# A change to a kernel

A Trainium2 kernel in raw Bass. Each change is traced through the code before it is run; then its result is given, and at the end why.

## The inputs

From the reference program:

~~~python
kernel_name = 'mk_adj_resnorm_d2_adj_512_050c91'
_drawn_inputs = setup_inputs
def setup_inputs(seed: int = 0):
    np.random.seed(seed)
    _w = jnp.asarray
    def _rec_inputs():
        import jax
        import jax.numpy as jnp
        _gk = jax.random.key(seed)
        x = -0.0002928 + 1 * jax.random.normal(jax.random.fold_in(_gk, 1), (3327, 512), jnp.float32)
        _a = jax.random.bernoulli(jax.random.fold_in(_gk, 2), 0.00961827, (3327, 3327))
        _af = _a.astype(jnp.float32)
        adj = _af
        return x, adj
    x, adj = _rec_inputs()
    def _L0_gnn_setup():
        import jax, jax.numpy as jnp
        import numpy as np
        N = 8192
        D = 512
        L = 2
        NEG_SLOPE = 0.01
        def _gat_layer(x, W, adj):
            proj = x @ W
            Wh, Ws = jnp.split(proj, 2, axis=-1)
            scores = Wh @ Ws.T
            a = jax.nn.softmax(scores, axis=-1) * adj
            out = a @ Wh
            out = out + x
            return jax.nn.leaky_relu(out, NEG_SLOPE)
        key = jax.random.key(seed)
        k1, k2, k3 = jax.random.split(key, 3)
        inputs = jax.random.normal(k1, (N, D), dtype=jnp.float32)
        adj = jax.random.randint(k2, (N, N), 0, 2).astype(jnp.float32)
        W_stack = jax.random.normal(k3, (L, D, 2 * D), dtype=jnp.float32) * (1.0 / np.sqrt(D))
        return {'inputs': inputs, 'adj': adj, 'W_stack': W_stack}
    _L0_gnn_all = _L0_gnn_setup()
    _L0_gnn_in = {k: v for k, v in _L0_gnn_all.items() if k in ('W_stack', )}
    del _L0_gnn_all
    def _L1_gnn_setup():
        import jax, jax.numpy as jnp
        import numpy as np
        def _bin_sign(v):
            return jnp.sign(v)
        def _bin_sign_z(v):
            return jnp.maximum(jnp.sign(v), 0.0)
        key = jax.random.key(seed)
        k1, k2, k3 = jax.random.split(key, 3)
        N, D_IN, D_OUT = (8192, 512, 512)
        x = jax.random.normal(k1, (N, D_IN), dtype=jnp.float32)
        support = jax.random.uniform(k2, (N, N), dtype=jnp.float32)
        weight = jax.random.normal(k3, (D_OUT, D_IN), dtype=jnp.float32)
        return {'x': x, 'support': support, 'weight': weight}
    _L1_gnn_all = _L1_gnn_setup()
    _L1_gnn_in = {k: v for k, v in _L1_gnn_all.items() if k in ('weight', )}
    del _L1_gnn_all
    return {
        "x": x,
        "adj": adj,
        "L0_gnn_W_stack": _L0_gnn_in["W_stack"],
        "L1_gnn_weight": _L1_gnn_in["weight"],
    }
def setup_inputs(seed=0):
    import zlib
    import numpy as np
    out = dict(_drawn_inputs(seed))
    spreads = {}
    factors = {}
    for name, (base, spread) in spreads.items():
        noise = np.random.default_rng([zlib.crc32(name.encode()), seed]).standard_normal(out[name].shape)
        drawn = base * np.exp(spread * noise) if base else spread * noise
        out[name] = jnp.asarray(drawn.astype(out[name].dtype))
    for name, factor in factors.items():
        out[name] = (out[name] * factor).astype(out[name].dtype)
    return out
~~~

## The kernel

This version passes the check below. Parts that the changes do not touch are left out, as marked.

~~~python
import math
from contextlib import ExitStack
import concourse.bass as bass
from concourse import mybir
from concourse.alu_op_type import AluOpType as ALU
ACT = mybir.ActivationFunctionType
F32 = mybir.dt.float32
F32R = mybir.dt.float32r
F16 = mybir.dt.float16
BF16 = mybir.dt.bfloat16
U16 = mybir.dt.uint16
U32 = mybir.dt.uint32
AX_X = mybir.AxisListType.X
REDUCE_MAX = bass.bass_isa.ReduceOp.max
P = 128
HI, LO = 0, 1
BANK = 512
SLOPE = 0.01
EPS = 1e-5
# ... lines 20 to 52 left out
def landed(t, b, transfers=1, ring=2):
    return (t - b) * (16 * transfers // ring) + 16 * transfers
class Chain:
    def __init__(self, engine, sem, per_tile=0):
        self.engine, self.sem, self.per_tile = engine, sem, per_tile
        self.base, self.done = 0, 0
    def tile(self, t):
        self.base, self.done = t * self.per_tile, 0
    def link(self, instruction):
        self.done += 1
        instruction.then_inc(self.sem, 1)
        self.engine.wait_ge(self.sem, self.base + self.done)
def build(nc, N, x, adj, adj_t, w_stack, weight, out):
    NP, D = x.shape
    T = NP // P
    DC = D // P
# ... lines 69 to 71 left out
    with ExitStack() as whole:
        def sem(name):
            return whole.enter_context(nc.semaphore(name))
        def keep(name, shape, dt):
            return whole.enter_context(nc.sbuf_tensor(name, shape, dt))
# ... lines 77 to 84 left out
        sems = {name: sem(name) for name in (
# ... lines 86 to 90 left out
            "exp_done", "masked", "probs_hi", "probs_split", "mixed", "accumulated", "x_used", "rows_done",
            "adj_checked", "pad_zeroed", "weight_loaded", "negative_made", "signs_made", "signs_turned",
            "above", "bits_turned", "sign_products", "products_kept")}
        sems.update({name: [sem(f"{name}{r}") for r in range(count)] for name, count in (
            ("w_loaded", 4), ("x_loaded", 4), ("x_turned", 4), ("keys_turned", 2), ("adj_loaded", 3), ("row_loaded", 2),
            ("first_loaded", 2), ("stored", 2), ("products_stored", 2),
            ("project_chain", LAYERS), ("attend_chain", LAYERS), ("adj_cast", LAYERS))})
        sems["q_ready"] = [[sem(f"q_ready{b}{n}") for n in range(3)] for b in (0, 1)]
        sems["probs_ready"] = [[sem(f"probs_ready{b}{u}") for u in (0, 1)] for b in range(LAG)]
# ... lines 100 to 108 left out
        with ExitStack() as s:
            values_at = ceil_div(nc.sbuf_base, 32) * 32
            held = {
                "values": s.enter_context(nc.sbuf_tensor("values", [P, T, 2, D], F16)),
                "keys_t": s.enter_context(nc.sbuf_tensor("keys_t", [P, 2, 7, 2, 2 * WIDE * P], F16)),
                "keys_last": s.enter_context(nc.sbuf_tensor("keys_last", [P, 2, DC, 2 * P], F16)),
                "banks": s.enter_context(nc.psum_tensor("banks", [P, 8, BANK], F32)),
            }
            def small(name, shape, dt):
                return s.enter_context(nc.sbuf_tensor(name, shape, dt))
            def at(offset, name, shape, dt):
                return nc.alloc_sbuf_tensor_at(name, shape, dt, offset=ARENA + offset)
            projects = [project(nc, sems, layer, dram, kept, held, small, at, T, DC, D) for layer in range(LAYERS)]
            held["products_r"] = nc.alloc_sbuf_tensor_at("products_r", [P, T, D], F32R, offset=values_at)
            signs = {}
            binary = binary_layer(nc, sem, sems, LAYERS, dram, kept, held, small, at, signs, T, DC, D)
            attends = [attend(nc, sems, layer, LAYERS, dram, kept, held, small, at, projects[layer],
# ... lines 126 to 161 left out
STEPS = 7
WIDE = 6
LAG = 3
RING, X_RING, FILL = 4, 3, 5
# ... lines 166 to 182 left out
AT_SIGNS_T, AT_BITS, AT_BITS_T, AT_WORK = AT_W16, AT_W16 + 4096, AT_W16 + 5120, AT_W16 + 8192
def project(nc, sems, layer, dram, kept, held, small, at, T, DC, D):
    norms2, row_scale, evict = (kept[n] for n in ("norms2", "row_scale", "evict"))
    scales = kept["scales"][:, layer]
    values, keys_t, keys_last, p_rows = (held[n] for n in ("values", "keys_t", "keys_last", "banks"))
# ... lines 188 to 203 left out
    H = D // 2
# ... lines 205 to 225 left out
    facts = small(f"facts_p{layer}", [P, 24], F32)
    roots = small(f"roots_p{layer}", [P, 2, T], F32)
    exponent = small(f"exponent_p{layer}", [P, T], U32)
# ... lines 229 to 237 left out
    chain = Chain(None, sems["project_chain"][layer])
# ... lines 239 to 251 left out
    def piece_of(k):
        return k // 2, slice(k % 2 * D, (k % 2 + 1) * D)
# ... lines 254 to 281 left out
    def scale_w(dve):
        chain.link(dve.memset(exponent[:], EXPONENT_BITS))
        dve.wait_ge(w_peak_all, layer + 1)
        chain.link(dve.tensor_scalar(facts[:, 2:3], facts[:, 1:2], LEAST_BOUND, None, ALU.max))
        chain.link(dve.reciprocal(facts[:, 3:4], facts[:, 2:3]))
        chain.link(dve.tensor_scalar(facts[:, 4:5], facts[:, 3:4], TOP, None, ALU.mult))
# ... lines 288 to 296 left out
    def piece_lo(dve, k):
        c, cols = piece_of(k)
        dve.wait_ge(w_hi, 2 * DC + k + 1)
        dve.scalar_tensor_tensor(out=w16[:, LO, c, cols], in0=w_piece[:], scalar=scales[:, W_SCALE:W_SCALE + 1],
                                 in1=w16[:, HI, c, cols], op0=ALU.mult, op1=ALU.subtract).then_inc(w_split, 1)
    def top_over_root(dve, out, squared_norms, spare):
        bits = spare.bitcast(U32)
        chain.link(dve.tensor_scalar(spare, squared_norms, LEAST_BOUND * LEAST_BOUND, None, ALU.max))
        chain.link(dve.tensor_scalar(bits, bits, 24, None, ALU.logical_shift_right))
        chain.link(dve.tensor_scalar(bits, bits, -1.0, TOP_OVER_ROOT, ALU.mult, ALU.add))
# ... lines 307 to 309 left out
    def scale_early_rows(dve):
        scale_rows(dve, slice(0, early))
    def scale_layer(dve):
# ... lines 313 to 316 left out
        chain.link(top_over_root(dve, facts[:, 11:12], facts[:, 6:7], facts[:, 20:21]))
        chain.link(dve.tensor_tensor(facts[:, 7:8], facts[:, 11:12], facts[:, 3:4], ALU.mult))
        chain.link(dve.tensor_scalar(facts[:, 7:8], facts[:, 7:8], VALUE_TOP / TOP / math.sqrt(D), None, ALU.mult))
        chain.link(dve.tensor_tensor(scales[:, SCALE:SCALE + 1].bitcast(U32), facts[:, 7:8].bitcast(U32),
                                     exponent[:, 0:1], ALU.bitwise_and))
        chain.link(dve.reciprocal(facts[:, 8:9], scales[:, W_SCALE:W_SCALE + 1]))
        chain.link(dve.tensor_tensor(facts[:, 9:10], facts[:, 8:9], scales[:, SCALE:SCALE + 1], ALU.mult))
        dve.wait_ge(row_scale_ready, row_scales(T - 1))
        chain.link(dve.reciprocal(roots[:, 1], row_scale[:]))
        dve.tensor_scalar(evict[:], roots[:, 1], facts[:, 9:10], None, ALU.mult).then_inc(evict_ready, 1)
        chain.link(dve.reciprocal(facts[:, 10:11], scales[:, SCALE:SCALE + 1]))
        chain.link(dve.tensor_tensor(scales[:, KEY_SCALE_INV2:KEY_SCALE_INV2 + 1],
                                     facts[:, 10:11], facts[:, 10:11], ALU.mult))
        chain.link(dve.tensor_scalar(scales[:, NEG_INV2:NEG_INV2 + 1],
                                     scales[:, KEY_SCALE_INV2:KEY_SCALE_INV2 + 1], -1.0, None, ALU.mult))
        chain.link(dve.tensor_scalar(scales[:, OUT_SCALE:OUT_SCALE + 1], facts[:, 10:11],
                                     1.0 / PROB_SCALE, None, ALU.mult))
# ... lines 334 to 349 left out
    def cols_of(side):
        return slice(D, 2 * D) if side == 0 else slice(0, D)
    def row_bank(t, side):
        i, two = t // 2, t % 2
        return p_rows[:, 3 + 4 * side if i == last_pair else 4 * (i % 2) + 2 * two + side]
    def load_x(sp, i):
        if first_pair + i >= RING:
            sp.wait_ge(load_sem(i), landed_load(i) - 16)
        if layer > 0:
            last = (first_pair - 1) * STEPS + min(i // 2, WIDE)
            sp.wait_ge(mixed, 2 * last + 2)
# ... lines 361 to 372 left out
    def turn_keys(sp, i):
        if i < J - 1:
            for half, done in ((HI, keys_hi), (LO, keys_lo)):
                sp.wait_ge(done, first_pair + i + 1)
# ... lines 377 to 379 left out
        else:
            sp.wait_ge(rows_made, 2 * (first_tile + T))
            for half, done in ((HI, keys_hi), (LO, keys_lo)):
                sp.wait_ge(done, first_pair + i + 1)
# ... lines 384 to 402 left out
    def x_lo_half(dve, t):
        dve.wait_ge(row_scale_ready, row_scales(t))
        dve.wait_ge(x_hi, first_tile + t + 1)
        dve.scalar_tensor_tensor(out=x16[:, t % X_RING, LO], in0=x_rows[:, t],
                                 scalar=row_scale[:, t:t + 1], in1=x16[:, t % X_RING, HI],
                                 op0=ALU.mult, op1=ALU.subtract).then_inc(x_lo, 1)
# ... lines 409 to 413 left out
    def values_lo_half(dve, i):
        dve.wait_ge(values_hi, first_pair + i + 1)
        dve.tensor_tensor(values[:, 2 * i:2 * i + 2, LO], va[i % 2][:].rearrange("p (t b) n -> p t (b n)", t=2),
                          values[:, 2 * i:2 * i + 2, HI], ALU.subtract).then_inc(values_lo, 1)
# ... lines 418 to 427 left out
    def keys_lo_half(dve, i):
# ... lines 429 to 432 left out
        dve.tensor_tensor(rows_of_keys(i)[:, LO, 0:used * H], keys_made(i).rearrange("p b n -> p (b n)"),
                          rows_of_keys(i)[:, HI, 0:used * H], ALU.subtract).then_inc(keys_lo, 1)
# ... lines 435 to 441 left out
    def sums_lo_half(dve, i):
        dve.wait_ge(sums_hi, first_pair + i + 1)
        dve.tensor_tensor(rows_of_sums(i)[:, LO], query_sums(i),
                          rows_of_sums(i)[:, HI], ALU.subtract).then_inc(sums_lo, 1)
    def begin_query_sums(dve, i):
# ... lines 447 to 452 left out
        dve.tensor_tensor(query_sum(i, S1), a[:, A21], a[:, A22], ALU.add).then_inc(queries_begun, 1)
        dve.tensor_tensor(query_sum(i, S3), a[:, A11], a[:, A21], ALU.subtract).then_inc(queries_begun, 1)
    def end_query_sums(pool, i):
        a = va[i % 2]
        done = 2 * (first_pair + i)
        pool.wait_ge(queries_begun, done + 1)
        if 1 <= i < last_pair:
            pool.wait_ge(sums_lo, first_pair + i)
        pool.tensor_tensor(query_sum(i, S2), query_sum(i, S1), a[:, A11], ALU.subtract).then_inc(queries_summed, 1)
        pool.wait_ge(queries_summed, done + 1)
        pool.tensor_tensor(query_sum(i, S4), a[:, A12], query_sum(i, S2), ALU.subtract).then_inc(queries_summed, 1)
    def copy_rows(act, t, side):
        i, two = t // 2, t % 2
        act.wait_ge(rows_made, 2 * (first_tile + t) + side + 1)
        bank = row_bank(t, side).rearrange("p (b n) -> p b n", n=H)
        if side == 0:
# ... lines 469 to 482 left out
        act.activation(into, bank, ACT.Copy, scale=evict[:, t:t + 1]).then_inc(rows_copied, 1)
    def last_rows(pe, k):
        t, side, c = T - 2 + k // 8, k // 4 % 2, k % 4
        if c == 0:
            pe.wait_ge(turn_sem(t), landed_turn(t))
            pe.wait_ge(rows_copied, 4 * (first_pair + last_pair - 1 + side) if t == T - 2
                       else 4 * (first_pair + last_pair) + 1 + side)
        for n, (xh, wh) in enumerate(((HI, HI), (HI, LO), (LO, HI))):
            last = pe.matmul(row_bank(t, side), turned(t)[:, xh * DC + c, :], w16[:, wh, c, cols_of(side)],
                             start=(c == 0 and n == 0), stop=(c == DC - 1 and n == 2))
        if c == DC - 1:
            last.then_inc(rows_made, 1)
# ... lines 495 to 531 left out
    def pool_program(pool):
        def sum_keys(i):
# ... lines 534 to 537 left out
            done = 4 * (first_pair + i) - 4 * layer
            pool.tensor_tensor(b[:, T1], b[:, B12], b[:, B11], ALU.subtract).then_inc(keys_summed, 1)
            pool.tensor_tensor(b[:, T3], b[:, B22], b[:, B12], ALU.subtract).then_inc(keys_summed, 1)
            pool.wait_ge(keys_summed, done + 1)
            pool.tensor_tensor(b[:, T2], b[:, B22], b[:, T1], ALU.subtract).then_inc(keys_summed, 1)
            pool.wait_ge(keys_summed, done + 3)
            pool.tensor_tensor(b[:, T4], b[:, B21], b[:, T2], ALU.subtract).then_inc(keys_summed, 1)
# ... lines 545 to 553 left out
    def act_program(act):
# ... lines 555 to 564 left out
        if layer == 0:
# ... lines 566 to 572 left out
            for side in (0, 1):
                for c in range(DC):
                    halve_w(c, cols_of(side))
                if side == 0:
# ... lines 577 to 592 left out
    def dve_program(dve):
        chain.engine = dve
        def square_rows(t):
            dve.wait_ge(load_sem(t // 2), landed_load(t // 2))
            chain.link(dve.tensor_tensor_reduce(dumped, x_rows[:, t], x_rows[:, t], 1.0, 0.0,
                                                ALU.mult, ALU.add, norms2[:, t:t + 1]))
        def lo_w(c, side):
            cols = cols_of(side)
            dve.wait_ge(w_hi, DC * side + c + 1)
            dve.scalar_tensor_tensor(out=w16[:, LO, c, cols], in0=w_raw[:, c, cols],
                                     scalar=scales[:, W_SCALE:W_SCALE + 1], in1=w16[:, HI, c, cols],
                                     op0=ALU.mult, op1=ALU.subtract).then_inc(w_split, 1)
# ... lines 605 to 608 left out
        if layer == 0:
            dve.wait_ge(squared, 2)
            scale_rows(dve, slice(0, 2))
# ... lines 612 to 620 left out
            scale_rows(dve, slice(2, FIRST))
            for side in (0, 1):
                for c in range(DC):
                    lo_w(c, side)
# ... lines 625 to 630 left out
        scale_rows(dve, slice(early, T))
# ... lines 632 to 640 left out
    def pe_program(pe):
        def make_rows(t, side):
# ... lines 643 to 645 left out
            elif layer > 0 and (two, side) == (1, 1):
                pe.wait_ge(accumulated, earlier_units - 1 + i)
            out = row_bank(t, side)
            cols = cols_of(side)
            for c in range(DC):
                if t == 0 and layer == 0:
                    pe.wait_ge(w_split, DC * side + c + 1)
                elif t == 0 and side == 0:
                    pe.wait_ge(w_split, 2 * DC + PIECES)
                for n, (xh, wh) in enumerate(((HI, HI), (HI, LO), (LO, HI))):
                    last = pe.matmul(out, x_t[:, t % RING, xh * DC + c, :], w16[:, wh, c, cols],
                                     start=(c == 0 and n == 0), stop=(c == DC - 1 and n == 2))
            last.then_inc(rows_made, 1)
# ... lines 659 to 675 left out
def attend(nc, sems, layer, layers, dram, kept, held, small, at, now, ahead, binary, signs, N, T, DC, D):
    norms2, var_eps, adj_low = (kept[n] for n in ("norms2", "var_eps", "adj_low"))
    scales = kept["scales"][:, layer]
    values, keys_t, keys_last, banks = (held[n] for n in ("values", "keys_t", "keys_last", "banks"))
# ... lines 680 to 684 left out
    (products_made, scores_copied, scores_read, shift_ready, drop_ready, drop_done, exp_done, masked, probs_hi,
     probs_split, mixed, accumulated, x_used, rows_done, adj_checked, pad_zeroed) = (
        sems[n] for n in ("products_made", "scores_copied", "scores_read", "shift_ready", "drop_ready", "drop_done",
                          "exp_done", "masked", "probs_hi", "probs_split", "mixed", "accumulated", "x_used",
                          "rows_done", "adj_checked", "pad_zeroed"))
    q_ready, adj_loaded, probs_ready = sems["q_ready"], sems["adj_loaded"], sems["probs_ready"]
# ... lines 691 to 694 left out
    own, adj_cast = sems["attend_chain"][layer], sems["adj_cast"]
# ... lines 696 to 702 left out
    H = D // 2
# ... lines 704 to 761 left out
    if last_layer:
        work = at(AT_WORK, f"work_a{layer}", [P, 2, D], F32)
# ... lines 764 to 769 left out
        product_rows = work[:].rearrange("p u d -> p (u d)").bitcast(F16).rearrange("p (u d) -> p u d", u=2)[:, :, 0:D]
    else:
        work = x_rows
        squares = at(AT_SQUARES, f"squares_a{layer}", [P, D], F32)
    peaks = small(f"peaks_a{layer}", [P, 2, 2, 3], F32)
    shift = small(f"shift_a{layer}", [P, 2, 2], F32)
    drop = small(f"drop_a{layer}", [P, 2, 2], F32)
    factor = small(f"factor_a{layer}", [P, LAG + 1, 2], F32)
    sums = small(f"sums_a{layer}", [P, LAG + 1, 2], F32)
    total = small(f"total_a{layer}", [P, 2], F32)
    r = small(f"r_a{layer}", [P, 4], F32)
    stats = small(f"stats_a{layer}", [P, 8], F32)
    waited = small(f"waited_a{layer}", [P, 1], F32)
    def slot(w):
        return (first_window + w) % 2
    def bank(w, name):
        return banks[:, (0, 4)[w % 2] + name, 0:2 * P]
    def out_bank(u):
        return banks[:, 3 + 4 * u]
# ... lines 789 to 814 left out
    def sp_program(sp):
        def load_adj(w, u):
# ... lines 817 to 825 left out
            sp.dma_start(adj_rows[:, n % ADJ_RING, 0:width(w)],
                         adj[t * P:(t + 1) * P, at_col:at_col + width(w)]).then_inc(adj_loaded[n % ADJ_RING], 16)
# ... lines 828 to 852 left out
        def store(t):
            sp.wait_ge(rows_done, layer * T + t + 1)
            sp.dma_start(rows_out[t * P:(t + 1) * P, :], work[:, t % 2]).then_inc(stored[t % 2], 16)
# ... lines 856 to 911 left out
    def sign_bank(t):
        return out_bank(1) if t < binary["made_here"] else banks[:, (2, 6)[t % 2]]
    def sign_product(pe, t):
# ... lines 915 to 923 left out
        for c in range(DC):
            last = pe.matmul(sign_bank(t), bits_t[:, c, :], signs_t[:, c], start=(c == 0), stop=(c == DC - 1))
        last.then_inc(sign_products, 1)
    if last_layer:
        signs["sign_product"] = sign_product
    def pe_program(pe):
        def strassen(w, name, q_block, k_block, first):
            cols = slice(step_of(w) * 2 * P, (step_of(w) + 1) * 2 * P)
            for c in range(2):
                for n, (qh, kh) in enumerate(passes):
                    last = pe.matmul(bank(w, name), queries(pair_of(w), q_block, qh, c),
# ... lines 935 to 937 left out
            last.then_inc(products_made, 1)
        def plain(w, name, u):
            for c in range(DC):
                for n, (qh, kh) in enumerate(passes):
                    last = pe.matmul(bank(w, name), queries(pair_of(w), (A11, A12, A21, A22)[2 * u + c // 2], qh, c % 2),
                                     keys_last[:, kh, c, :],
                                     start=(c == 0 and n == 0), stop=(c == DC - 1 and n == 2))
            last.then_inc(products_made, 1)
        def mix(w, u, piece):
# ... lines 947 to 960 left out
            for j in range(piece * tiles // 2, (piece + 1) * tiles // 2):
                for n, (ph, vh) in enumerate(passes):
                    last = pe.matmul(out_bank(u), probs_t[:, turned_slot(w), u, ph * tiles + j, :],
                                     values[:, 4 * step_of(w) + j, vh, :],
                                     start=(j == 0 and n == 0), stop=(j == tiles - 1 and n == 2))
            if piece == 1:
                last.then_inc(mixed, 1)
# ... lines 968 to 1029 left out
    def act_program(act):
        def copy_scores(w, n):
# ... lines 1032 to 1037 left out
            act.activation(quarter(w, u, odd), as_quarter(bank(w, SET_A)), ACT.Copy).then_inc(scores_copied, 1)
# ... lines 1039 to 1060 left out
        def keep_product(t):
            act.wait_ge(sign_products, t + 1)
            if t < binary["made_here"]:
                act.wait_ge(stored[t % 2], 16 * (first_pair + t // 2 + 1))
                act.activation(product_rows[:, t % 2], out_bank(1), ACT.Copy).then_inc(products_kept, 1)
            else:
                act.wait_ge(products_made, products_before(windows - STEPS + 2))
                act.activation(binary["home"](t), sign_bank(t).rearrange("p (two n) -> p two n", two=2),
# ... lines 1069 to 1122 left out
    def pool_program(pool):
        casts = sum(casts_of(before, layers, J) for before in range(layer))
        for w in range(windows):
# ... lines 1126 to 1129 left out
            for u in (0, 1):
                n = unit(w, u)
                pool.wait_ge(adj_loaded[n % ADJ_RING], 16 * (n // ADJ_RING + 1))
                pool.wait_ge(exp_done, n + 1)
                piece = row[:, slot(w), u, 0:width(w)]
                pool.tensor_tensor(piece, piece, adj_rows[:, n % ADJ_RING, 0:width(w)],
                                   ALU.mult).then_inc(masked, 1)
# ... lines 1137 to 1144 left out
    def dve_program(dve):
        chain = Chain(dve, own)
        if ahead:
            ahead["chain"].engine = dve
        def read_sum(w, u, odd, name):
            dve.tensor_tensor_reduce(quarter(w, u, odd), quarter(w, u, odd), as_quarter(bank(w, name)),
                                     1.0, LOWEST, ALU.add, ALU.max,
# ... lines 1152 to 1160 left out
        def read_rest(w):
            if wide(w):
                dve.wait_ge(products_made, products_before(w) + 6)
                dve.tensor_scalar(quarter(w, 1, 0), as_quarter(bank(w, SET_A)), 1.0, LOWEST, ALU.mult, ALU.max,
# ... lines 1165 to 1167 left out
            else:
                for u, name in ((0, SET_A), (1, SET_B)):
                    dve.wait_ge(products_made, products_before(w) + u + 1)
                    dve.tensor_scalar(row[:, slot(w), u, 0:valid(w)], bank(w, name)[:, 0:valid(w)],
                                      1.0, LOWEST, ALU.mult, ALU.max,
# ... lines 1173 to 1175 left out
        def make_shift(w):
            b, step = slot(w), step_of(w)
            among = slice(0, 2) if step == 0 else slice(0, 3) if wide(w) else slice(1, 3)
            dve.wait_ge(scores_read, reads_before(w) + (4 if wide(w) else 2))
            chain.link(dve.reduce_max(peaks[:, 1 - b, :, 2], peaks[:, b, :, among], AX_X))
            dve.tensor_scalar(shift[:, b], peaks[:, 1 - b, :, 2], scales[:, NEG_INV2:NEG_INV2 + 1], None,
                              ALU.mult).then_inc(shift_ready, 1)
            if step > 0:
                dve.wait_ge(shift_ready, first_window + w + 1)
                dve.tensor_tensor(drop[:, b], shift[:, b], shift[:, 1 - b], ALU.subtract).then_inc(drop_ready, 1)
        def split(w, u):
# ... lines 1187 to 1189 left out
            dve.scalar_tensor_tensor(out=half[:, width(w):2 * width(w)], in0=row[:, slot(w), u, 0:width(w)],
                                     scalar=PROB_SCALE, in1=half[:, 0:width(w)],
                                     op0=ALU.mult, op1=ALU.subtract).then_inc(probs_split, 1)
        def add_total(w):
            dve.wait_ge(exp_done, through(w, 1))
            if step_of(w) == 0:
                chain.link(dve.tensor_copy(total[:], sums[:, sum_slot(w)]))
            else:
                dve.wait_ge(drop_done, drops_to(w))
                chain.link(dve.tensor_tensor(total[:], total[:], factor[:, sum_slot(w)], ALU.mult))
                chain.link(dve.tensor_tensor(total[:], total[:], sums[:, sum_slot(w)], ALU.add))
        def accumulate(w, u):
# ... lines 1202 to 1205 left out
            if step_of(w) == 0:
                dve.tensor_copy(acc[:, u], out_bank(u)).then_inc(accumulated, 1)
            else:
                dve.wait_ge(accumulated, through(w - 1, u))
                dve.scalar_tensor_tensor(out=acc[:, u], in0=acc[:, u], scalar=factor[:, sum_slot(w), u:u + 1],
                                         in1=out_bank(u), op0=ALU.mult, op1=ALU.add).then_inc(accumulated, 1)
        def add_rows(i):
            dve.wait_ge(accumulated, through(STEPS * i + WIDE, 1))
            chain.link(dve.reciprocal(r[:, 0:2], total[:]))
            chain.link(dve.tensor_scalar(r[:, 2:4], r[:, 0:2], scales[:, OUT_SCALE:OUT_SCALE + 1], None, ALU.mult))
            for u in (0, 1):
# ... lines 1217 to 1220 left out
                dve.scalar_tensor_tensor(out=work[:, u], in0=acc[:, u], scalar=r[:, 2 + u:3 + u],
                                         in1=x_rows[:, u], op0=ALU.mult, op1=ALU.add).then_inc(x_used, 1)
        def make_y(i, u):
            t = 2 * i + u
            g = layer * T + t
            y = work[:, u]
            dve.wait_ge(x_used, used(i, u + 1))
            if not last_layer:
                dve.scalar_tensor_tensor(out=y, in0=y, scalar=SLOPE, in1=y,
                                         op0=ALU.mult, op1=ALU.max).then_inc(rows_done, 1)
                dve.wait_ge(rows_done, g + 1)
                chain.link(dve.tensor_tensor_reduce(squares[:], y, y, 1.0, 0.0,
                                                    ALU.mult, ALU.add, norms2[:, t:t + 1]))
            else:
                chain.link(dve.scalar_tensor_tensor(out=y, in0=y, scalar=SLOPE, in1=y,
                                                    op0=ALU.mult, op1=ALU.max))
                dve.wait_ge(first_loaded[u], 16 * (i + 1))
                dve.tensor_tensor(y, y, x_rows[:, u], ALU.add).then_inc(x_used, 1)
                dve.wait_ge(x_used, used(i, u + 3))
                chain.link(dve.bn_stats(stats[:, 0:6], y))
                dve.memset(waited[:], 0.0)
                chain.link(dve.bn_aggr(stats[:, 6:8], stats[:, 0:6]))
                chain.link(dve.tensor_scalar(var_eps[:, t:t + 1], stats[:, 7:8], EPS, None, ALU.add))
                dve.tensor_scalar(y, y, stats[:, 6:7], None, ALU.subtract).then_inc(rows_done, 1)
                dve.wait_ge(rows_done, g + 1)
# ... lines 1246 to 1248 left out
        def check_adj(w, u):
            n = unit(w, u)
            dve.wait_ge(adj_loaded[n % ADJ_RING], 16 * (n // ADJ_RING + 1))
            words = adj_rows[:, n % ADJ_RING, 0:width(w)].bitcast(U16).rearrange("p (c two) -> p two c", two=2)
            dve.reduce_max(adj_low[:, n:n + 1], words[:, 0], AX_X).then_inc(adj_checked, 1)
        def make_signs(q):
            cols = slice(q * D, (q + 1) * D)
# ... lines 1256 to 1261 left out
            dve.scalar_tensor_tensor(out=sign_rows[:, cols], in0=weight_rows[:, cols], scalar=0.0, in1=negative[:, cols],
                                     op0=ALU.is_gt, op1=ALU.subtract).then_inc(signs_made, 1)
# ... lines 1264 to 1269 left out
                read_first(w)
            if w == 0:
                now["keys_lo_half"](dve, J - 2)
            if w == 3:
                now["begin_query_sums"](dve, J - 1)
            if not last_layer and 0 <= w - 1 < windows:
                check_adj(w - 1, 0)
                check_adj(w - 1, 1)
            if last_layer and w == 2:
                binary["find_low_bits"](dve)
            if last_layer and w == 8:
                binary["note_low_bits"](dve)
            if i >= 1 and step == 3 and i <= J:
                add_rows(i - 1)
            for t, u in late_tiles(w, 5, 6) if last_layer else late_tiles(w, 4, 5):
                make_y(t // 2, u)
            if 0 <= w - 1 < windows:
                split(w - 1, 0)
            if 0 <= w - LAG < windows:
                add_total(w - LAG)
                accumulate(w - LAG, 0)
            if w < windows and wide(w):
                read_second(w)
            if w == 0:
                now["sums_lo_half"](dve, J - 2)
            if 0 <= w - 1 < windows:
                split(w - 1, 1)
            if w == 3:
                now["keys_lo_half"](dve, J - 1)
            if w == 4:
                now["values_lo_half"](dve, J - 1)
                now["sums_lo_half"](dve, J - 1)
            if last_layer and 0 <= w - 6 < DC:
                make_signs(w - 6)
            if ahead:
                if piece_windows.get(w - 1, pieces) < pieces:
                    ahead["see_piece"](dve, piece_windows[w - 1])
                    if piece_windows[w - 1] == pieces - 1:
                        ahead["peak_of_pieces"](dve)
                elif w - 1 in piece_windows:
                    ahead["piece_lo"](dve, piece_windows[w - 1] - pieces)
                if piece_windows.get(w - 7, -1) == pieces - 1:
                    ahead["join_w_peaks"](dve)
                    ahead["scale_w"](dve)
                if w == windows - 2:
                    ahead["scale_early_rows"](dve)
                if 0 <= w - windows < FILL:
                    ahead["x_lo_half"](dve, w - windows)
            if 0 <= w - LAG < windows:
                accumulate(w - LAG, 1)
    return {"sp": sp_program, "pool": pool_program, "act": act_program, "dve": dve_program, "pe": pe_program,
            "turn_first_queries": turn_first_queries}
AT_Y_IN, AT_WORK_B, AT_Y_ROWS = AT_W16 + 12288, AT_Q_EVEN, AT_Q_EVEN + 4096
AT_ADJ_RAW, AT_ADJ_HI, AT_ADJ_LO = AT_KB, AT_KB + 13312, AT_KB + 26624
ADJ16_RING, OUT_RING, EARLY_TILES = 8, 6, 5
def binary_layer(nc, sem, sems, layers, dram, kept, held, small, at, signs, T, DC, D):
    var_eps, adj_low = kept["var_eps"], kept["adj_low"]
    products_r, keys_t, banks = (held[n] for n in ("products_r", "keys_t", "banks"))
    centred, products_in, adj_t, adj_t16, out = (dram[n] for n in ("centred", "products", "adj_t", "adj_t16", "out"))
    above, products_made, products_kept, scores_read, accumulated, stored, products_stored, adj_cast, keys_turned = (
        sems[n] for n in ("above", "products_made", "products_kept", "scores_read", "accumulated", "stored",
# ... lines 1331 to 1340 stand in the diff
    LINKS = 5
    J = T // 2
    HOMES = 2 * 7 * 2
    F = 2 * P
    GROUPS = (slice(0, 7), slice(7, 14), slice(14, T - 4))
    MADE_HERE = T - 4
    units = 2 * layers * J * STEPS
    fragments = keys_t[:].rearrange("p h b c n -> p (h b c) n")
    root = small("root_b", [P, T], F32)
    rstd = small("rstd_b", [P, T], F32)
    flag = small("flag_b", [P, 2], F32)
    low_row = at(AT_PEAKS, "low_row_b", [P, P], F32)
# ... lines 1353 to 1358 stand in the diff
    adj_lo = at(AT_ADJ_LO, "adj_lo_b", [P, T * P], F32R)
    y_in = at(AT_Y_IN, "y_in_b", [P, 2, D], F32)
    work = at(AT_WORK_B, "work_b", [P, 2, D], F32)
    y_rows = at(AT_Y_ROWS, "y_rows_b", [P, 2, D], F32)
    def home(k):
        at_row, step = 2 * (k % (HOMES // 2)), k // (HOMES // 2)
        return fragments[:, at_row:at_row + 2, step * F:(step + 1) * F]
    def adj16(t):
        r = t % ADJ16_RING
        at_row, step = T // 2 * (r % 2), 2 + r // 2
# ... lines 1369 to 1374 stand in the diff
        group = GROUPS[g]
        scores_past(sp, group.start // (HOMES // 2))
        for u in (0, 1):
            sp.wait_ge(products_stored[u], 16 * (group.stop // 2 + (group.stop % 2 if u == 0 else 0)))
        for k in range(group.start, group.stop):
            sp.dma_start(home(k), products_in[k * P:(k + 1) * P, :].rearrange("p (two n) -> p two n", two=2)).then_inc(
                products_loaded[g], 16)
    def load_adj16(sp, t):
        r = t % ADJ16_RING
        if t < ADJ16_RING:
            scores_past(sp, 2 + r // 2)
            if t == 0:
                for layer in range(layers):
                    sp.wait_ge(adj_cast[layer], 16 * casts_of(layer, layers, J))
        else:
            sp.wait_ge(sums_done, t - ADJ16_RING + 1)
        sp.dma_start(adj16(t), adj_t16[t * P:(t + 1) * P, :].rearrange("p (r n) -> p r n", n=F)).then_inc(
            adj16_loaded[r], 16)
    def find_low_bits(dve):
        dve.reduce_max(flag[:, 0:1], adj_low[:], AX_X).then_inc(low_bits_found, 1)
    def gather_low_bits(sp):
        sp.wait_ge(low_bits_found, 1)
        for turned in keys_turned:
            sp.wait_ge(turned, 16 * (layers * (J + 1) - 2))
        sp.dma_start(low_row[0:1], flag[:, 0:1]).then_inc(low_bits_gathered, 16)
    def note_low_bits(dve):
        dve.wait_ge(low_bits_gathered, 16)
        dve.reduce_max(flag[0:1, 1:2], low_row[0:1], AX_X).then_inc(low_bits_max, 1)
        dve.wait_ge(low_bits_max, 1)
        dve.tensor_copy(has_low[0:1], flag[0:1, 1:2]).then_inc(low_bits_ready, 1)
    def if_low_bits(engine, body):
        engine.wait_ge(low_bits_ready, 1)
        low = engine.value_load(has_low[0:1, 0:1], min_val=0, max_val=LOW_BITS)
        with engine.If(low > 0):
            body()
    def sp_program(sp):
        def split_tiles():
            sp.wait_ge(rows_done, T)
            for t, b in row_tiles(sp, T):
                if from_tile(t, 1):
                    sp.wait_ge(adj_lo_made, t)
# ... lines 1416 to 1421 stand in the diff
            sp.wait_ge(products_stored[b], 16 * MADE_HERE // 2)
    def pe_program(pe):
        def products_there(k):
            for g, group in enumerate(GROUPS):
                if k == group.start:
                    pe.wait_ge(products_loaded[g], 16 * (group.stop - group.start))
            if k >= MADE_HERE:
                pe.wait_ge(products_kept, k + 1)
        def add_products(t, ks):
            for k in ks:
                if t < EARLY_TILES:
                    products_there(k)
                last = pe.matmul(out_bank(t).rearrange("p (two n) -> p two n", two=2),
                                 adj16(t)[:, k // 2, k % 2 * P:(k % 2 + 1) * P], home(k),
                                 start=(k == 0), stop=(k == T - 1))
            return last
        def split_tiles():
            pe.wait_ge(products_wide, 1)
            for t, b in row_tiles(pe, T):
                pe.wait_ge(adj_lo_made, t + 1)
                pe.wait_ge(rows_done, T + t - 1 if from_tile(t, 2) else T)
                for k in range(T):
                    for half in (adj_hi, adj_lo):
                        last = pe.matmul(out_bank(b), half[:, k * P:(k + 1) * P], products_r[:, k, :],
                                         start=(k == 0 and half is adj_hi),
                                         stop=(k == T - 1 and half is adj_lo))
                last.then_inc(sums_done, 1)
        pe.wait_ge(scores_read, layers * J * (4 * WIDE + 2))
        for t in range(EARLY_TILES):
            pe.wait_ge(adj16_loaded[t], 16)
            if t == 4:
                pe.wait_ge(accumulated, units)
            add_products(t, range(T - 2))
            if t in (2, 3):
                signs["sign_product"](pe, T - 4 + t)
        for t in range(EARLY_TILES):
            add_products(t, (T - 2, T - 1)).then_inc(sums_done, 1)
        for t in range(EARLY_TILES, T):
# ... lines 1460 to 1466 stand in the diff
            if fixed(t):
                act.wait_ge(stored[t % 2], 16 * ((layers - 1) * J + t // 2 + 1))
            else:
                act.wait_ge(stored[b], 16 * layers * J)
            act.dma_start(y_in[:, b], centred[bass.ds(t * P, P), :]).then_inc(y_loaded[b], 16)
        def copy_hi(t):
            act.wait_ge(adj_loaded, 16 * (t + 1))
            if from_tile(t, 1):
                act.wait_ge(sums_done, T + t)
            act.activation(adj_hi[:], adj_raw[:], ACT.Copy).then_inc(adj_hi_made, 1)
# ... lines 1477 to 1482 stand in the diff
                load_y(t + 2, b)
        def split_tiles():
            load_y(0, 0)
            load_y(1, 1)
            for t, b in row_tiles(act, T):
# ... lines 1488 to 1494 stand in the diff
        act.activation(root[:], var_eps[:], ACT.Sqrt).then_inc(roots, 1)
        for t in range(T):
# ... lines 1497 to 1503 stand in the diff
            dve.tensor_tensor(adj_lo[:], adj_raw[:], adj_hi[:].bitcast(F32), ALU.subtract).then_inc(adj_lo_made, 1)
        chain = Chain(dve, own, LINKS)
        def finish_tile(t, b, bank, done):
            stores = 16 * done // 2
            chain.tile(done + t)
            dve.wait_ge(y_loaded[b], landed(t, b) + stores)
            chain.link(dve.tensor_scalar(work[:, b], y_in[:, b], rstd[:, bass.ds(t, 1)], None, ALU.mult))
            dve.wait_ge(sums_done, done + t + 1)
            chain.link(dve.scalar_tensor_tensor(out=work[:, b], in0=bank, scalar=0.0,
                                                in1=work[:, b], op0=ALU.max, op1=ALU.add))
            chain.link(dve.bn_stats(stats[:, b, 0:6], work[:, b]))
            dve.memset(waited[:], 0.0)
            chain.link(dve.bn_aggr(stats[:, b, 6:8], stats[:, b, 0:6]))
            dve.tensor_scalar(std[:, b, 0:1], stats[:, b, 7:8], EPS, None, ALU.add).then_inc(var_made, 1)
# ... lines 1518 to 1530 stand in the diff
            for k in range(T):
                last = dve.tensor_copy(products_r[:, k].rearrange("p (two n) -> p two n", two=2), home(k))
            last.then_inc(products_wide, 1)
            for t, b in row_tiles(dve, T):
                make_lo(t)
                finish_tile(t, b, out_bank(b), T)
# ... lines 1537 to 1544 stand in the diff
            "find_low_bits": find_low_bits, "gather_low_bits": gather_low_bits, "note_low_bits": note_low_bits}
def kernel(x, adj, L0_gnn_W_stack, L1_gnn_weight):
    import numpy as np
    import concourse.bacc as bacc
    from concourse.bass_utils import run_bass_kernel_spmd
    x, adj = np.asarray(x), np.asarray(adj)
    n, d = x.shape
    padded = ceil_div(n, P) * P
    tiles = padded // P
    x_rows = np.zeros((padded, d), x.dtype)
    x_rows[:n] = x
    adj_rows = np.zeros((padded, padded), adj.dtype)
    adj_rows[:n, :n] = adj
    adj_blocks = np.ascontiguousarray(adj_rows.reshape(tiles, P, tiles, P).transpose(0, 3, 2, 1))
    arrays = {
        "x_rows": x_rows,
        "adj_rows": adj_rows,
        "adj_blocks": adj_blocks.reshape(padded, padded),
        "w_stack": np.ascontiguousarray(L0_gnn_W_stack),
        "weight": np.ascontiguousarray(L1_gnn_weight),
    }
    nc = bacc.Bacc("TRN2", target_bir_lowering=False, num_devices=1, dynamic_dma_scratch_size=2048)
    aps = [nc.dram_tensor(name, a.shape, mybir.dt.from_np(a.dtype), kind="ExternalInput").ap()
           for name, a in arrays.items()]
    result = nc.dram_tensor("result", (padded, d), F32, kind="ExternalOutput").ap()
    build(nc, n, *aps, result)
    got = run_bass_kernel_spmd(nc, [arrays], core_ids=[0])
    return got.results[0]["result"][:n]
~~~

## The check

Each version is built for the chip and then run in the instruction-level simulator with its race detector on. The run must end, and the outputs must be finite and agree with the reference within bounds. A version can fail by a data race, a semaphore race, a deadlock, NaN or inf, wrong values, a read of memory that it has not written, or a refusal by the build. The simulator fills memory that was never written with NaN and refuses most reads of bytes that still belong to an earlier tile.

## Change 1, to the kernel above

~~~diff
--- before.py
+++ after.py
@@ -1331,10 +1331,10 @@
                           "products_stored", "adj_cast", "keys_turned"))
     names = ("roots", "rstd_made", "low_bits_found", "low_bits_gathered", "low_bits_max",
              "low_bits_ready", "adj_hi_made", "adj_lo_made", "sums_done", "var_made", "std_made",
-             "rows_done", "dve_chain", "products_wide", "adj_loaded")
+             "rows_done", "dve_chain", "products_wide", "adj_loaded", "half_summed", "end_chain", "end_half_done")
     (roots, rstd_made, low_bits_found, low_bits_gathered, low_bits_max,
      low_bits_ready, adj_hi_made, adj_lo_made, sums_done, var_made, std_made,
-     rows_done, own, products_wide, adj_loaded) = (sem(f"{n}_b") for n in names)
+     rows_done, own, products_wide, adj_loaded, half_summed, end_chain, end_half_done) = (sem(f"{n}_b") for n in names)
     products_loaded = [sem(f"products_loaded{i}_b") for i in range(3)]
     y_loaded, out_stored = ([sem(f"{n}{b}_b") for b in (0, 1)] for n in ("y_loaded", "out_stored"))
     adj16_loaded = [sem(f"adj16_loaded{r}_b") for r in range(ADJ16_RING)]
@@ -1353,6 +1353,7 @@
     has_low = small("has_low_b", [P, 1], mybir.dt.int32)
     stats = small("stats_b", [P, 2, 8], F32)
     std = small("std_b", [P, 2, 4], F32)
+    end_stats = small("end_stats_b", [P, 2, 6], F32)
     waited = small("waited_b", [P, 1], F32)
     adj_raw = at(AT_ADJ_RAW, "adj_raw_b", [P, T * P], F32)
     adj_hi = at(AT_ADJ_HI, "adj_hi_b", [P, T * P], F32R)
@@ -1369,6 +1370,8 @@
         return fragments[:, at_row:at_row + T // 2, step * F:(step + 1) * F].bitcast(BF16)
     def out_bank(t):
         return banks[:, (0, 1, 4, 5, 3, 7)[t % OUT_RING]]
+    def end_bank(t, side):
+        return out_bank(t)[:, 0:F] if side == 0 else banks[:, 2, 0:F]
     def scores_past(sp, step):
         sp.wait_ge(products_made, (layers * J - 1) * (7 * WIDE + 2) + 7 * (step + 1))
     def load_products(sp, g):
@@ -1416,6 +1419,8 @@
                 sp.dma_start(adj_raw[:], adj_t[bass.ds(t * P, P), :]).then_inc(adj_loaded, 16)
         for t in range(ADJ16_RING, T):
             load_adj16(sp, t)
+        sp.wait_ge(rows_done, T)
+        sp.dma_start(out[(T - 1) * P:T * P, F:2 * F], y_rows[:, 1, F:2 * F]).then_inc(out_stored[1], 16)
         if_low_bits(sp, split_tiles)
         for b in (0, 1):
             sp.wait_ge(stored[b], 16 * J * layers)
@@ -1460,7 +1465,15 @@
             pe.wait_ge(adj16_loaded[t % ADJ16_RING], 16 * (t // ADJ16_RING + 1))
             if t >= OUT_RING:
                 pe.wait_ge(rows_done, t - OUT_RING + 1)
-            add_products(t, range(T)).then_inc(sums_done, 1)
+            if t < T - 1:
+                add_products(t, range(T)).then_inc(sums_done, 1)
+                continue
+            for side, done in ((0, half_summed), (1, sums_done)):
+                for k in range(T):
+                    last = pe.matmul(end_bank(t, side),
+                                     adj16(t)[:, k // 2, k % 2 * P:(k % 2 + 1) * P], home(k)[:, side],
+                                     start=(k == 0), stop=(k == T - 1))
+                last.then_inc(done, 1)
         if_low_bits(pe, split_tiles)
     def act_program(act):
         def load_y(t, b):
@@ -1477,6 +1490,10 @@
         def finish_tile(t, b, done):
             act.wait_ge(var_made, done + t + 1)
             act.activation(std[:, b, 1:2], std[:, b, 0:1], ACT.Sqrt).then_inc(std_made, 1)
+            if done == 0 and t == T - 1:
+                act.wait_ge(end_half_done, 1)
+                act.dma_start(out[t * P:(t + 1) * P, 0:F], y_rows[:, b, 0:F]).then_inc(out_stored[b], 16)
+                return
             act.wait_ge(rows_done, done + t + 1)
             act.dma_start(out[bass.ds(t * P, P), :], y_rows[:, b]).then_inc(out_stored[b], 16)
             if before_end(t, 2, T):
@@ -1488,7 +1505,7 @@
                 copy_hi(t)
                 finish_tile(t, b, T)
             for b in (0, 1):
-                act.wait_ge(out_stored[b], 2 * 16 * (T // 2))
+                act.wait_ge(out_stored[b], 2 * 16 * (T // 2) + 16 * b)
         load_y(0, 0)
         load_y(1, 1)
         act.wait_ge(above, T)
@@ -1497,7 +1514,7 @@
             finish_tile(t, t % 2, 0)
         if_low_bits(act, split_tiles)
         for b in (0, 1):
-            act.wait_ge(out_stored[b], 16 * (T // 2))
+            act.wait_ge(out_stored[b], 16 * (T // 2) + 16 * b)
     def dve_program(dve):
         def make_lo(t):
             dve.wait_ge(adj_hi_made, t + 1)
@@ -1518,13 +1535,32 @@
             dve.wait_ge(std_made, done + t + 1)
             chain.link(dve.reciprocal(std[:, b, 2:3], std[:, b, 1:2]))
             if from_tile(t, 2):
-                dve.wait_ge(out_stored[b], landed(t - 2, b) + stores)
+                dve.wait_ge(out_stored[b], landed(t - 2, b) + stores + (16 * b if done else 0))
             dve.tensor_scalar(y_rows[:, b], work[:, b], stats[:, b, 6:7], std[:, b, 2:3],
                               ALU.subtract, ALU.mult).then_inc(rows_done, 1)
             assert chain.done == LINKS
+        def finish_end(t, b):
+            links = Chain(dve, end_chain)
+            parts = [slice(side * F, (side + 1) * F) for side in (0, 1)]
+            dve.wait_ge(y_loaded[b], landed(t, b))
+            links.link(dve.tensor_scalar(work[:, b], y_in[:, b], rstd[:, t:t + 1], None, ALU.mult))
+            for side, summed, count in ((0, half_summed, 1), (1, sums_done, t + 1)):
+                dve.wait_ge(summed, count)
+                links.link(dve.scalar_tensor_tensor(out=work[:, b, parts[side]], in0=end_bank(t, side), scalar=0.0,
+                                                    in1=work[:, b, parts[side]], op0=ALU.max, op1=ALU.add))
+                links.link(dve.bn_stats(end_stats[:, side], work[:, b, parts[side]]))
+            dve.memset(waited[:], 0.0)
+            links.link(dve.bn_aggr(stats[:, b, 6:8], end_stats[:].rearrange("p s n -> p (s n)")))
+            dve.tensor_scalar(std[:, b, 0:1], stats[:, b, 7:8], EPS, None, ALU.add).then_inc(var_made, 1)
+            dve.wait_ge(std_made, t + 1)
+            links.link(dve.reciprocal(std[:, b, 2:3], std[:, b, 1:2]))
+            dve.wait_ge(out_stored[b], landed(t - 2, b))
+            for side, done in ((0, end_half_done), (1, rows_done)):
+                dve.tensor_scalar(y_rows[:, b, parts[side]], work[:, b, parts[side]], stats[:, b, 6:7], std[:, b, 2:3],
+                                  ALU.subtract, ALU.mult).then_inc(done, 1)
         def split_tiles():
             for b in (0, 1):
-                dve.wait_ge(out_stored[b], 16 * (T // 2))
+                dve.wait_ge(out_stored[b], 16 * (T // 2) + 16 * b)
             for g, group in enumerate(GROUPS):
                 dve.wait_ge(products_loaded[g], 16 * (group.stop - group.start))
             dve.wait_ge(products_kept, T)
@@ -1537,8 +1573,9 @@
         dve.wait_ge(roots, 1)
         dve.reciprocal(rstd[:], root[:]).then_inc(rstd_made, 1)
         dve.wait_ge(rstd_made, 1)
-        for t in range(T):
+        for t in range(T - 1):
             finish_tile(t, t % 2, out_bank(t), 0)
+        finish_end(T - 1, (T - 1) % 2)
         if_low_bits(dve, split_tiles)
     return {"sp": sp_program, "pe": pe_program, "act": act_program, "dve": dve_program, "home": home,
             "made_here": MADE_HERE, "load_products": load_products, "load_adj16": load_adj16,
~~~

### Trace

1. Hunks in order.
 - Three semaphores are added: `half_summed`, `end_chain`, `end_half_done`.
 - `end_stats` [P, 2, 6] F32 is added.
 - `end_bank` gives `out_bank(t)[:, 0:F]` or `banks[:, 2, 0:F]`.
 - SP waits `rows_done >= T` and stores the right half of the last tile from `y_rows[:, 1]`, incrementing `out_stored[1]`.
 - PE does the last tile as two halves.
 - ACT stores the left half of the last tile and returns; its final `out_stored` waits grow by `16 * b`.
 - DVE gets `finish_end`; the main loop stops at T - 1; the split-branch waits grow by `16 * b`.

2. Numbers. N = 3327 pads to 3328, so T = 26, J = 13, D = 512, F = 256. The last tile is t = 25, b = 1. `end_bank(25, 0)` is index 25 % 6 = 1, bank 1; `end_bank(25, 1)` is bank 2. `MADE_HERE` = 22.

3. Is bank 1 free when PE starts t = 25? Its previous user is t = 19, read by DVE before rows_done reaches 20. PE waits `rows_done, t - OUT_RING + 1` = 20. Closed.

4. Is bank 2 free? No `out_bank` names bank 2: the ring is 0, 1, 4, 5, 3, 7. Its late user is `sign_bank(24)`, from `(2, 6)[t % 2]`, written when the binary loop is at t = 2. ACT reads it in `keep_product(24)`. PE passes `products_there(24)` and `products_there(25)`, waiting `products_kept` 25 and 26, before finishing the early tiles. Score reads were fenced earlier by `pe.wait_ge(scores_read, layers * J * (4 * WIDE + 2))`. The last reader of bank 2 is therefore done long before t = 25.

5. Do the two accumulation groups disturb each other? Each has `start` at k = 0 and `stop` at k = 25. The Trainium skill's PSUM page says a first matmul clears written bits over its whole 2 KiB bank; banks 1 and 2 differ, so neither clears the other. Columns 256 to 511 of either bank are not read. While PE writes bank 2, DVE reads bank 1, so there is no bank collision. DVE reads bank 2 only after `sums_done >= 26`.

6. PE operands and counts. `home(k)` is [P, 2, 256]; `home(k)[:, side]` is [P, 256] and contiguous. The stationary slice is unchanged at [P, 128]. `adj16_loaded[1]` needs 16 * (25 // 8 + 1) = 64, met by loads 1, 9, 17, 25. `half_summed` reaches 1; `sums_done` goes 25 to 26 after side 1. Right columns of the product go to bank 2 and to `parts[1]`, matching.

7. `finish_end` chain. `Chain(dve, end_chain)` starts with base 0. The links are scale (1), left sum (2), left `bn_stats` (3), right sum (4), right `bn_stats` (5), `bn_aggr` (6), reciprocal (7). Each is waited immediately, and the semaphore is new, so each wait equals the exact count. The read of `stats[:, b, 7:8]` follows link 6; the reads of `std[:, b, 2:3]` and `work` follow link 7. `end_stats` is fully written, six values per side, before `bn_aggr` reads twelve.

8. Are the statistics right? Each side has 256 values, and aggregation over two equal six-value records gives the mean and variance of 512. The Trainium skill does not say how the records are laid out; the passing call aggregates one such record, and twelve values in a row are two. The operands are SBUF, F32. Each sum has one PSUM input, which VectorE allows.

9. `var_made` is 25 after t = 24 and becomes 26. ACT at t = 25 waits 26, takes the root of `std[:, 1, 0:1]`, raises `std_made` to 26, and DVE waits 26. `y_loaded[1]` needs landed(25, 1) = 24 * 8 + 16 = 208, which is thirteen loads. Closed.

10. Overwrite of `y_rows[:, 1]`. DVE waits `out_stored[1]` for landed(23, 1) = 22 * 8 + 16 = 192. The tiles 1, 3, ..., 23 make twelve stores, 192. Can the new SP or ACT store fill this wait? SP waits `rows_done` 26 and ACT waits `end_half_done` 1; both increments come from DVE instructions after the 192 wait. They cannot.

11. The two last stores. ACT reads columns 0:F after `end_half_done`; DVE may still write F:2F, which is disjoint. SP reads F:2F after `rows_done` 26, raised by the right-half write. Both add to `out_stored[1]`: 192 + 32 = 224. The only later wait outside the branch is ACT's, 16 * 13 + 16 = 224, the full total, so no partial completion of either transfer satisfies it. For b = 0 it stays 208. The early return on ACT skips only the wait and store it replaces and a `load_y` that `before_end(25, 2, 26)` would not make.

12. Could SP's new wait block anyone? It follows the last `load_adj16`; apart from ACT's closing wait for 224, which `rows_done` 26 does not depend on, no main-path work on PE, ACT or DVE for t = 25 needs a later SP instruction. No cycle.

13. The low-bits branch. `finish_tile` there calls `chain.tile(done + t)`, base (26 + 0) * 5 = 130. The main loop now gives `own` only 25 * 5 = 125, since the last tile uses `end_chain`. The first link in the branch makes 126 and waits for 131: DVE would hang there. Is the branch entered? `check_adj` takes the low 16 bits of each adjacency word; `adj` is Bernoulli cast to float32, so the words are 0x00000000 or 0x3F800000, and the padding is zero. `has_low` is 0 and `engine.If(low > 0)` skips the body on every engine. The defect is real but not reached with these inputs.

14. Build. `end_stats` takes 48 bytes per partition and three semaphores are added. The lines setting the arena base are left out; growth is small. In `finish_tile` of ACT, `done == 0 and t == T - 1` short-circuits when t is dynamic, because done is 26. The static `t * P` slice is used only in the Python loop.

15. Weighing. The only failing path found is the chain count in the untaken branch. The riskiest new access on the taken path is PE writing bank 2, closed by the `products_kept` waits, then the shared `out_stored[1]`, closed by the 224 total. The forecast is a pass.

Verdict before the run: it passes the check (chance of passing: 88 in 100).

### Result

The version passed the check.

## Why change 1 passed

A near version failed with a data race:

~~~text
PsumBankConflict: PSUM bank conflict (core 0): DVE READ(banks) and the earlier PE WRITE(banks) both use PSUM bank 1, partitions 0-31, and nothing orders them: the earlier instruction is PE instruction #13286 and engine DVE is only synchronized with PE instructions through #13260.
Prior Instruction I-33455 :  PE Matmult out=[dt.float32@banks_set+768:[[4096, 128], [1, 256]]] in=[dt.float16@keys_t_set+35584:[[43008, 128], [1, 256]], dt.bfloat16@keys_t_set+39040:[[43008, 128], [1, 128]]] start_tensor_calc=False stop_tensor_calc=True tile_size=(128, 128) tile_position=(0, 0)  update:S[sums_done_b]++1
[cut]
~~~

From that version to this one (the hunks that bear on the fault; 3 others are left out):

~~~diff
--- before.py
+++ after.py
@@ -1371,4 +1371,6 @@
     def out_bank(t):
         return banks[:, (0, 1, 4, 5, 3, 7)[t % OUT_RING]]
+    def end_bank(t, side):
+        return out_bank(t)[:, 0:F] if side == 0 else banks[:, 2, 0:F]
     def scores_past(sp, step):
         sp.wait_ge(products_made, (layers * J - 1) * (7 * WIDE + 2) + 7 * (step + 1))
@@ -1469,5 +1471,5 @@
             for side, done in ((0, half_summed), (1, sums_done)):
                 for k in range(T):
-                    last = pe.matmul(out_bank(t)[:, side * F:(side + 1) * F],
+                    last = pe.matmul(end_bank(t, side),
                                      adj16(t)[:, k // 2, k % 2 * P:(k % 2 + 1) * P], home(k)[:, side],
                                      start=(k == 0), stop=(k == T - 1))
@@ -1545,5 +1547,5 @@
             for side, summed, count in ((0, half_summed, 1), (1, sums_done, t + 1)):
                 dve.wait_ge(summed, count)
-                links.link(dve.scalar_tensor_tensor(out=work[:, b, parts[side]], in0=bank[:, parts[side]], scalar=0.0,
+                links.link(dve.scalar_tensor_tensor(out=work[:, b, parts[side]], in0=end_bank(t, side), scalar=0.0,
                                                     in1=work[:, b, parts[side]], op0=ALU.max, op1=ALU.add))
                 links.link(dve.bn_stats(end_stats[:, side], work[:, b, parts[side]]))
~~~

The place most exposed is the overlap that the change creates: DVE reads the left half of the last tile while PE still sums the right half. `end_bank(25, 0)` is bank 1, and `end_bank(25, 1)` is bank 2 through `banks[:, 2, 0:F]`, so the read and the writes use different banks. The right half is read only after `sums_done` reaches 26.

The near version wrote both halves into `out_bank(t)`. Its message shows PE writing `banks_set+768`, which is 512 + 256: the right half of bank 1. That matmul raises `sums_done_b`. DVE was ordered only through PE #13260, and 13286 - 13260 = 26, the T matmuls of side 1. So #13260 is the last matmul of side 0, the one behind `half_summed`. The DVE reader is likely the left-half `scalar_tensor_tensor`; the cut message does not print it.

The deciding rule is stated by the message and by the Trainium skill's PSUM page: two engines on one bank and quadrant must be ordered, even at disjoint columns. On a chip the page gives `PSUM_COLLISION` and wrong data (not run).

Bank 2 itself is free, since its last user, `sign_bank(24)`, is copied out before `products_kept` reaches 25, which PE waits for.

The trace in hindsight. The forecast was right. Step 5 decided it, by placing the halves in banks 1 and 2; step 4 showed bank 2 free.

Recounted: 208 for `y_loaded[1]`, 192 before the last stores, 224 after them, 64 for `adj16_loaded[1]`, seven links on `end_chain`.

Step 8 rested on a guess about how two `bn_stats` records lie together; the pass settles that for the simulator. Step 14 rested partly on left-out lines for space; the build settles it.

The fault that step 13 names is in the passing version: `own` ends the main loop at 125, the branch starts from base 130, so its first link gives 126 and waits for 131. The hang is not run, because 0x00000000 and 0x3F800000 have zero low halves and the branch is skipped.

To carry over. When a change lets VectorE read one part of a PSUM result while TensorE still sums another, check that the parts lie in different banks and not merely in different columns, and that the borrowed bank's last reader is waited for. When a tile moves to a new chain semaphore, recount later users whose base assumes the old one.
